# A change to a kernel

A Trainium2 kernel in Tile. Each change is traced through the code before it is run; then its result is given, and at the end why.

## The inputs

The reference program's inputs, by name, type and shape:

~~~text
x: float32 [4, 1024, 1024]
fside_BxSxS_0: float32 [4, 1024, 1024]
cond_512: float32 [4, 256]
L0_cond_w: float32 [1024]
L0_cond_u: float32 [1024]
L0_ffn_weight: float32 [1024, 1024]
L0_ffn_bias: float32 [1024]
~~~

## The kernel

This version passes the check below.

~~~python
from contextlib import ExitStack
import math
import concourse.bass as bass
import concourse.tile as tile
from concourse import mybir
from concourse.masks import make_identity
from concourse._compat import with_exitstack
F32 = mybir.dt.float32
F32R = mybir.dt.float32r
AF = mybir.ActivationFunctionType
ALU = mybir.AluOpType
AX = mybir.AxisListType
E30 = math.exp(30.0)
G_MIN = 2.0**-40
F32_MAX = 3.4028234663852886e38
@with_exitstack
def kernel_body(
    ctx: ExitStack,
    tc: tile.TileContext,
    x: bass.AP,
    kv: bass.AP,
    time_emb: bass.AP,
    w: bass.AP,
    u: bass.AP,
    weight: bass.AP,
    bias: bass.AP,
    out: bass.AP,
):
    nc = tc.nc
    P = 128
    B, T, C = x.shape
    TD = time_emb.shape[1]
    NT = T // P
    NC = C // P
    H = 512
    NH = T // H
    PER = H // P
    const = ctx.enter_context(tc.tile_pool(name="const", bufs=1))
    gpool = ctx.enter_context(tc.tile_pool(name="gpool", bufs=3 * NC))
    rows = ctx.enter_context(tc.tile_pool(name="rows", bufs=2))
    gate_rows = ctx.enter_context(tc.tile_pool(name="gate_rows", bufs=3))
    resid = ctx.enter_context(tc.tile_pool(name="resid", bufs=2))
    work = ctx.enter_context(tc.tile_pool(name="work", bufs=2))
    eu_pool = ctx.enter_context(tc.tile_pool(name="eu_pool", bufs=3))
    own = ctx.enter_context(tc.tile_pool(name="own", bufs=2))
    den_pool = ctx.enter_context(tc.tile_pool(name="den_pool", bufs=3))
    num_pool = ctx.enter_context(tc.tile_pool(name="num_pool", bufs=3))
    ps_c = ctx.enter_context(tc.tile_pool(name="ps_c", bufs=1, space=bass.MemoryType.PSUM))
    ps_k = ctx.enter_context(tc.tile_pool(name="ps_k", bufs=1, space=bass.MemoryType.PSUM))
    ps_g = ctx.enter_context(tc.tile_pool(name="ps_g", bufs=1, space=bass.MemoryType.PSUM))
    ps_o = ctx.enter_context(tc.tile_pool(name="ps_o", bufs=2, space=bass.MemoryType.PSUM))
    ps_t = ctx.enter_context(tc.tile_pool(name="ps_t", bufs=1, space=bass.MemoryType.PSUM))
    k_rows = {}
    sg_rows = {}
    x_res = {}
    x_pairs = {}
    k_ps = {}
    sg_ps = {}
    dens = {}
    nums = {}
    eus = {}
    euks = {}
    gated = {}
    inits = {}
    prods = {}
    z_sb = {}
    turned = {}
    w_rows = {}
    def log_exp_tables():
        nc.scalar.preload_act_table_set("natural_log_exp_and_others")
    def column_block(t, g):
        b, cc = divmod(g, NC)
        return t[b, :, cc * P : (cc + 1) * P].rearrange("(n p) c -> p n c", p=P)
    def load_k(g):
        t = rows.tile([P, NT, P], F32, tag="k_rows", name=f"k_rows_{g}")
        nc.sync.dma_start(out=t, in_=column_block(kv, g))
        k_rows[g] = t
    def load_gate(g):
        t = gate_rows.tile([P, NT, P], F32, tag="sg_rows", name=f"sg_rows_{g}")
        nc.sync.dma_start(out=t, in_=column_block(x, g))
        sg_rows[g] = t
    def act_gate(g):
        nc.scalar.activation(sg_rows[g], sg_rows[g], AF.Sigmoid)
    def group(q):
        b, r = divmod(q, NH * NC)
        h, oc = divmod(r, NC)
        return b, h, oc
    def pair_of(t, q):
        b, h, oc = group(q)
        return t[b, h * H : (h + 1) * H, oc * P : (oc + 2) * P].rearrange(
            "(n p) c -> p n c", p=P
        )
    def hold(q, t):
        x_pairs[q] = t
        x_res[q], x_res[q + 1] = t[:, :, :P], t[:, :, P:]
    def stage(q):
        t = resid.tile([P, PER, 2 * P], F32, tag="x_res", name=f"staged_{q}")
        hold(q, t)
    def store(q):
        nc.sync.dma_start(out=pair_of(out, q), in_=x_pairs[q])
    def add_x(b, n):
        rows = slice(2 * n * P, 2 * (n + 1) * P)
        nc.gpsimd.dma_start(
            out=out[b, rows, :], in_=x[b, rows, :], accum_op=ALU.add, max_dma_last_dim=8192
        )
    def column(tag, *shape):
        return const.tile([P, *shape], F32, tag=tag, name=tag)
    ident = column("ident", P)
    make_identity(nc, ident)
    setup = own.tile([P, T], F32, tag="euk", name="setup")
    ub_rows = setup[: 2 * NC, :P]
    w_channels = setup[:NC, H : H + P]
    ones = setup[:B, P : 2 * P]
    emb = setup[:B, 2 * P : 2 * P + TD]
    tf_col = const.tile([B, 1], F32, tag="tf_col", name="tf_col")
    tf_diag = const.tile([B, B], F32, tag="tf_diag", name="tf_diag")
    wub = column("wub", 3, NC)
    bias_col = wub[:, 2, :]
    half = column("half", B)
    neg_s = column("neg_s", B)
    ew = column("ew", NC)
    dec0 = column("dec0", NC)
    decay = column("decay", B, NC)
    gain = column("gain", B, NC)
    inv_g = column("inv_g", B, NC)
    ln_g = column("ln_g", B, NC)
    u_g = column("u_g", B, NC)
    top = column("top", B, NC)
    floor = column("floor", B, NC)
    bank = ps_c.tile([P, H], F32, tag="bank", name="bank")
    decay_ps = bank[:, : B * NC].rearrange("p (b n) -> p b n", n=NC)
    edge = column("edge", B, NC)
    def scalars_of_batches():
        nc.vector.memset(ones, 1.0)
        nc.vector.tensor_reduce(tf_col, emb, AX.X, ALU.add)
        nc.scalar.activation(tf_col, tf_col, AF.Exp, scale=-1.0)
        nc.vector.tensor_scalar(tf_col, tf_col, 1.0, F32_MAX, ALU.add, ALU.min)
        nc.vector.reciprocal(tf_col, tf_col)
        nc.vector.tensor_scalar(tf_diag, ident[:B, :B], tf_col, None, ALU.mult)
    def spread_tf():
        tf = ps_t.tile([P, B], F32, tag="turned", name="tf")
        nc.tensor.matmul(tf, ones, tf_diag, start=True, stop=True)
        return tf
    def decay_of_channels(wub_ps):
        nc.tensor.transpose(wub_ps[:, :NC], w_channels, ident[:NC, :NC])
        nc.vector.tensor_copy(wub[:, 0, :], wub_ps[:, :NC])
        nc.scalar.activation(ew, wub[:, 0, :], AF.Exp)
        nc.scalar.activation(dec0, ew, AF.Exp, scale=-1.0)
    def others_of_channels(wub_ps):
        ub = wub_ps[:, NC : 3 * NC]
        nc.tensor.transpose(ub, ub_rows, ident[: 2 * NC, : 2 * NC])
        nc.scalar.copy(wub[:, 1:, :], ub.rearrange("p (i n) -> p i n", n=NC))
    def over_batches(t):
        return t.unsqueeze(1).to_broadcast([P, B, NC])
    def scalars_of_both(tf):
        nc.vector.tensor_scalar(half, tf, 0.5, 0.5, ALU.mult, ALU.add)
        nc.vector.tensor_mul(
            decay, over_batches(dec0), half.unsqueeze(2).to_broadcast([P, B, NC])
        )
        nc.vector.tensor_copy(decay_ps, decay)
        nc.gpsimd.tensor_scalar(gain, decay, -1.0, 1.0, ALU.mult, ALU.add)
        nc.gpsimd.tensor_scalar(edge, decay, 1.0, None, ALU.add)
        nc.gpsimd.tensor_mul(gain, gain, edge)
        nc.gpsimd.tensor_scalar(gain, gain, G_MIN, None, ALU.max)
    def scalars_of_own_terms():
        nc.scalar.activation(ln_g, gain, AF.Ln)
        nc.gpsimd.tensor_sub(u_g, over_batches(wub[:, 1, :]), ln_g)
        nc.vector.reciprocal(inv_g, gain)
        nc.gpsimd.tensor_scalar(top, inv_g, E30, None, ALU.mult)
        nc.gpsimd.tensor_mul(edge, decay, inv_g)
        nc.gpsimd.tensor_scalar(floor, inv_g, 1e-8, None, ALU.mult)
    def scalars_needed_late(tf):
        nc.vector.tensor_scalar(neg_s, tf, -0.2, -0.8, ALU.mult, ALU.add)
        nc.gpsimd.tensor_scalar(neg_s, neg_s, 1.0 / C, None, ALU.mult)
    wT = const.tile([P, NC, C], F32R, tag="wT", name="wT")
    alpha = const.tile([P, NC], F32, tag="alpha", name="alpha")
    out_scale = column("out_scale", B, NC)
    shift = const.tile([P, 1], F32, tag="shift", name="shift")
    def load_weight(oc):
        wr = resid.tile([P, C], F32, tag="x_res", name=f"w_rows_{oc}")
        nc.sync.dma_start(out=wr, in_=weight[oc * P : (oc + 1) * P, :])
        w_rows[oc] = wr
    def prepare_weight(oc):
        wr = w_rows[oc]
        for h in range(NC // PER):
            tr = ps_o.tile([P, PER, P], F32, tag="po", name=f"wtr_{oc}_{h}")
            for j in range(PER):
                ic = h * PER + j
                nc.tensor.transpose(tr[:, j, :], wr[:, ic * P : (ic + 1) * P], ident)
            nc.scalar.activation(
                wT[:, h * PER : (h + 1) * PER, oc * P : (oc + 1) * P],
                tr,
                AF.Sign,
                scale=2.0**100,
                bias=shift,
            )
        nc.scalar.activation(wr, wr, AF.Abs, accum_out=alpha[:, oc : oc + 1])
    def out_scales():
        for b in range(B):
            nc.scalar.activation(
                out_scale[:, b, :], alpha, AF.Copy, scale=neg_s[:, b : b + 1]
            )
    def pe_transpose_k(g):
        kT = ps_k.tile([P, T], F32, tag="kT", name=f"kT_{g}")
        for s in range(NT):
            nc.tensor.transpose(kT[:, s * P : (s + 1) * P], k_rows[g][:, s, :], ident)
        k_ps[g] = kT
    def pe_transpose_gate(g):
        t = ps_g.tile([P, T], F32, tag="sgT", name=f"sgT_{g}")
        for s in range(NT):
            nc.tensor.transpose(t[:, s * P : (s + 1) * P], sg_rows[g][:, s, :], ident)
        sg_ps[g] = t
    def act_exponentials(g):
        b, cc = divmod(g, NC)
        den = den_pool.tile([P, T], F32, tag="den", name=f"den_{g}")
        nc.scalar.activation(den, k_ps[g], AF.Exp)
        dens[g] = den
    def act_own_exponentials(g):
        b, cc = divmod(g, NC)
        eu = eu_pool.tile([P, T], F32, tag="eu", name=f"eu_{g}")
        nc.scalar.activation(eu, k_ps[g], AF.Exp, bias=u_g[:, b, cc : cc + 1])
        eus[g] = eu
    halves = [slice(h * H, (h + 1) * H) for h in range(NH)]
    first_parts = [slice(0, H // 2), slice(H // 2, H), slice(H, T)]
    first_rows = []
    first_ps = []
    def load_first_k():
        for i, ts in enumerate(first_parts):
            t = rows.tile([P, NT, P], F32, tag="k_rows", name="k_rows_0") if i == 0 else (
                eu_pool.tile([P, NT, P], F32, tag="eu", name=f"k_rows_0_{i}")
            )
            blocks = slice(ts.start // P, ts.stop // P)
            nc.sync.dma_start(out=t[:, blocks, :], in_=column_block(kv, 0)[:, blocks, :])
            first_rows.append(t)
            if i == 0:
                nc.sync.dma_start(out=emb, in_=time_emb)
    def pe_transpose_first_k(i):
        ts = first_parts[i]
        pool, tag = (ps_k, "kT") if i == 2 else (ps_o, "po")
        t = pool.tile([P, ts.stop - ts.start], F32, tag=tag, name=f"kT_0_{i}")
        for j in range(ts.start // P, ts.stop // P):
            at = j * P - ts.start
            nc.tensor.transpose(t[:, at : at + P], first_rows[i][:, j, :], ident)
        first_ps.append(t)
    def act_first_exponentials(i):
        if i == 0:
            dens[0] = den_pool.tile([P, T], F32, tag="den", name="den_0")
        nc.scalar.activation(dens[0][:, first_parts[i]], first_ps[i], AF.Exp)
    def first_numerator(i):
        ts = first_parts[i]
        if i == 0:
            nums[0] = num_pool.tile([P, T], F32, tag="num", name="num_0")
        num = nums[0]
        nc.vector.scalar_tensor_tensor(
            num[:, ts], dens[0][:, ts], E30, first_ps[i], ALU.min, ALU.mult
        )
        nc.vector.tensor_tensor_scan(
            num[:, ts],
            decay_ps[:, 0, :1].to_broadcast([P, ts.stop - ts.start]),
            num[:, ts],
            num[:, ts.start - 1 : ts.start] if i else 0.0,
            ALU.mult,
            ALU.add,
        )
    def first_own_terms():
        eu = eu_pool.tile([P, T], F32, tag="eu", name="eu_0")
        euk = own.tile([P, T], F32, tag="euk", name="euk_0")
        eus[0], euks[0] = eu, euk
        for i, ts in enumerate(first_parts):
            nc.scalar.activation(eu[:, ts], first_ps[i], AF.Exp, bias=u_g[:, 0, :1])
            nc.vector.scalar_tensor_tensor(
                euk[:, ts], eu[:, ts], top[:, 0, :1], first_ps[i], ALU.min, ALU.mult
            )
    def pool_clamp(g):
        nc.gpsimd.tensor_scalar(dens[g], dens[g], E30, 0.0, ALU.min, ALU.max)
    def dve_numerator_terms(g):
        num = num_pool.tile([P, T], F32, tag="num", name=f"num_{g}")
        nc.vector.scalar_tensor_tensor(num, dens[g], E30, k_ps[g], ALU.min, ALU.mult)
        nums[g] = num
    def dve_own_terms(g):
        b, cc = divmod(g, NC)
        euk = own.tile([P, T], F32, tag="euk", name=f"euk_{g}")
        nc.vector.scalar_tensor_tensor(
            euk, eus[g], top[:, b, cc : cc + 1], k_ps[g], ALU.min, ALU.mult
        )
        euks[g] = euk
    def decay_row(g):
        b, cc = divmod(g, NC)
        return decay_ps[:, b, cc : cc + 1].to_broadcast([P, T])
    def forward(g, t):
        nc.vector.tensor_tensor_scan(t, decay_row(g), t, 0.0, ALU.mult, ALU.add)
    def act_edge(g, t, which):
        b, cc = divmod(g, NC)
        init = work.tile([P, 1], F32, tag=which, name=f"{which}_{g}")
        nc.scalar.activation(
            init, t[:, T - 1 :], AF.Copy, scale=edge[:, b, cc : cc + 1]
        )
        inits[g, which] = init
    def backward(g, t, which):
        back = t[:, ::-1]
        nc.vector.tensor_tensor_scan(
            back, decay_row(g), back, inits[g, which], ALU.mult, ALU.add
        )
    def dma_own_numerator(g):
        nc.gpsimd.dma_start(out=nums[g], in_=euks[g], accum_op=ALU.add)
    def dve_denominator(g, ts=slice(0, T)):
        b, cc = divmod(g, NC)
        nc.vector.scalar_tensor_tensor(
            dens[g][:, ts], eus[g][:, ts], top[:, b, cc : cc + 1], dens[g][:, ts],
            ALU.min, ALU.add,
        )
    def floor_den(g, ts=slice(0, T), engine=nc.gpsimd):
        b, cc = divmod(g, NC)
        engine.tensor_scalar(
            dens[g][:, ts], dens[g][:, ts], F32_MAX, floor[:, b, cc : cc + 1],
            ALU.min, ALU.max,
        )
    def act_log(g, ts=slice(0, T)):
        b, cc = divmod(g, NC)
        nc.scalar.activation(
            eus[g][:, ts], dens[g][:, ts], AF.Ln, scale=gain[:, b, cc : cc + 1]
        )
    def act_reciprocal(g, ts=slice(0, T)):
        b, cc = divmod(g, NC)
        rec = eus[g][:, ts]
        nc.scalar.activation(
            rec, rec, AF.Exp, scale=-1.0, bias=ln_g[:, b, cc : cc + 1]
        )
    def den_product(g, ts=slice(0, T), engine=nc.gpsimd):
        engine.tensor_mul(dens[g][:, ts], dens[g][:, ts], eus[g][:, ts])
    def num_product(g, ts=slice(0, T), engine=nc.gpsimd):
        engine.tensor_mul(nums[g][:, ts], nums[g][:, ts], eus[g][:, ts])
    def dve_newton_gate(g, ts=slice(0, T)):
        den = dens[g][:, ts]
        nc.vector.scalar_tensor_tensor(
            den, den, -2.0, sg_ps[g][:, ts], ALU.add, ALU.mult
        )
    def gated_product(g, ts=slice(0, T), engine=nc.gpsimd):
        engine.tensor_mul(nums[g][:, ts], dens[g][:, ts], nums[g][:, ts])
    def act_hi(g, h):
        t = gpool.tile([P, 2, H], F32R, tag="gated", name=f"gated_{g}_{h}")
        nc.scalar.copy(t[:, 0, :], nums[g][:, h * H : (h + 1) * H])
        gated[divmod(g, NC) + (h,)] = t
    def lo_part(g, h, engine=nc.gpsimd):
        t = gated[divmod(g, NC) + (h,)]
        engine.tensor_sub(
            t[:, 1, :], nums[g][:, h * H : (h + 1) * H], t[:, 0, :].bitcast(F32)
        )
    def pe_product(q, blocks):
        b, h, oc = group(q)
        if q not in prods:
            prods[q] = ps_o.tile([P, H], F32, tag="po", name=f"po_{q}")
        for cc in blocks:
            for i in range(2):
                nc.tensor.matmul(
                    prods[q],
                    wT[:, cc, oc * P : (oc + 1) * P],
                    gated[b, cc, h][:, i, :],
                    start=(cc == 0 and i == 0),
                    stop=(cc == NC - 1 and i == 1),
                )
    def act_scale(q):
        b, h, oc = group(q)
        one = slice(oc, oc + 1)
        z = work.tile([P, H], F32, tag="z", name=f"z_{q}")
        nc.scalar.activation(
            z, prods[q], AF.Identity, scale=out_scale[:, b, one], bias=bias_col[:, one]
        )
        z_sb[q] = z
    def pe_turn(q):
        t = ps_t.tile([P, PER, P], F32, tag="turned", name=f"turned_{q}")
        for s in range(PER):
            nc.tensor.transpose(t[:, s, :], z_sb[q][:, s * P : (s + 1) * P], ident)
        turned[q] = t
    wide = {}
    x_rows = {}
    last = B - 1
    def load_x_rows(n, pool, tag):
        t = pool.tile([P, C], F32, tag=tag, name=f"x_rows_{n}")
        nc.sync.dma_start(out=t, in_=x[last, n * P : (n + 1) * P, :])
        x_rows[n] = t
    alpha_of_rows = const.tile([NC, P], F32, tag="alpha_of_rows", name="alpha_of_rows")
    alpha_dram = nc.dram_tensor("alpha_of_last", (C,), F32, kind="Internal").ap()
    def store_alpha():
        t = ps_t.tile([NC, P], F32, tag="turned", name="alpha_turned")
        nc.tensor.transpose(t, out_scale[:, last, :], ident)
        nc.scalar.copy(alpha_of_rows, t)
        nc.sync.dma_start(
            out=alpha_dram.rearrange("(n p) -> n p", p=P), in_=alpha_of_rows
        )
    def load_along_rows(pool, tag, name, values):
        t = pool.tile([P, C], F32, tag=tag, name=name)
        nc.sync.dma_start(out=t, in_=values.unsqueeze(0).to_broadcast([P, C]))
        return t
    def open_wide(n, part):
        if n == 2:
            wide[2, 0] = ps_t.tile([P, H], F32, tag="turned", name="wide_t")
            wide[2, 1] = bank
        elif n in (0, 3, 5):
            pool, tag = (ps_g, "sgT") if n == 3 else (ps_k, "kT")
            t = pool.tile([P, 2, H], F32, tag=tag, name=f"wide_{n}")
            wide[n, 0], wide[n, 1] = t[:, 0, :], t[:, 1, :]
        else:
            t = ps_o.tile([P, H], F32, tag="po", name=f"wide_{n}_{part}")
            wide[n, part] = t
    def pe_wide_columns(t, n, cols, blocks):
        h, s = divmod(n, PER)
        for cc in blocks:
            for i in range(2):
                nc.tensor.matmul(
                    t,
                    gated[last, cc, h][:, i, s * P : (s + 1) * P],
                    wT[:, cc, cols],
                    start=(cc == 0 and i == 0),
                    stop=(cc == NC - 1 and i == 1),
                )
    def pe_wide_product(n, part, blocks):
        if (n, part) not in wide:
            open_wide(n, part)
        pe_wide_columns(wide[n, part], n, columns(part), blocks)
    def dve_add_bias(n):
        nc.vector.tensor_add(x_rows[n], x_rows[n], bias_rows)
    def columns(part):
        return slice(part * H, (part + 1) * H)
    def leave_columns(ps, n, cols):
        width = cols.stop - cols.start
        t = work.tile([P, width], F32, tag="z", name=f"wide_{n}_{cols.start}")
        nc.vector.tensor_mul(t, ps, alpha_rows[:, cols])
        xs = x_rows[n][:, cols]
        nc.vector.tensor_add(xs, xs, t)
    def leave_wide(n, part):
        leave_columns(wide[n, part], n, columns(part))
    def store_wide(n, part):
        rows = out[last, n * P : (n + 1) * P, columns(part)]
        nc.sync.dma_start(out=rows, in_=x_rows[n][:, columns(part)])
    def finish_wide(n):
        dve_add_bias(n)
        nc.sync.dma_start(out=out[last, n * P : (n + 1) * P, :], in_=x_rows[n])
    def act_leave(q):
        if q % 2 == 0:
            stage(q)
        nc.scalar.copy(x_res[q], turned[q])
        if q % 2 == 1:
            store(q - 1)
    steps = B * NC
    lag = NC + 1
    front, back = range(NC // 2), range(NC // 2, NC)
    parts = {g: [[] for _ in range(5)] for g in range(steps)}
    late = {g: [] for g in range(steps)}
    groups = NH * NC
    def pieces(qs):
        return [(q, part) for q in qs for part in (front, back)]
    def fill(g, part, items):
        for i, piece in enumerate(items):
            ahead, at = divmod(part + i, 5)
            parts[g + ahead][at].append(piece)
    for g in range(lag, 2 * NC + 1):
        for part, piece in enumerate(pieces((2 * (g - lag), 2 * (g - lag) + 1))):
            parts[g][part].append(piece)
    q, g = groups, 2 * NC
    fill(g, 4, pieces(range(q, 2 * q)))
    parts[g + 1][0] = [(q, range(NC // 2, NC - 1))]
    parts[g + 1][1].insert(0, (q, range(NC - 1, NC)))
    q, g = 2 * groups, 3 * NC
    for i in range(2):
        parts[g - 1][2 + i].append((q + i, front))
        parts[g][1 + i].append((q + i, range(NC // 2, NC - 1)))
        late[g + 1].append((q + i, range(NC - 1, NC)))
    for part, piece in enumerate(pieces((q + 2, q + 3))):
        parts[g + 1][1 + part].append(piece)
    fill(g + 2, 0, pieces(range(q + 4, q + groups)))
    adds = {g: [] for g in range(steps + 1)}
    for b in range(B - 1):
        for n in range(NT // 2):
            adds[min((b + 2) * NC + 2 * n, steps)].append((b, n))
    with tc.manual_schedule():
        nc.scalar.dma_start(out=w_channels, in_=w.rearrange("(n c) -> n c", c=P))
        log_exp_tables()
        load_first_k()
        for i, v in enumerate((u, bias)):
            nc.gpsimd.dma_start(
                out=ub_rows[i * NC : (i + 1) * NC, :],
                in_=v.rearrange("(n c) -> n c", c=P),
            )
        load_k(1)
        load_gate(0)
        load_gate(1)
        nc.vector.memset(shift, 2.0**-60)
        wub_ps = ps_g.tile([P, T], F32, tag="sgT", name="wub_ps")
        scalars_of_batches()
        decay_of_channels(wub_ps)
        pe_transpose_first_k(0)
        tf = spread_tf()
        act_first_exponentials(0)
        scalars_of_both(tf)
        pe_transpose_first_k(1)
        act_first_exponentials(1)
        pe_transpose_first_k(2)
        act_first_exponentials(2)
        others_of_channels(wub_ps)
        first_numerator(0)
        first_numerator(1)
        scalars_of_own_terms()
        first_numerator(2)
        first_own_terms()
        scalars_needed_late(tf)
        fresh, ready, scaled, leaving = [], [], [], []
        def product(pieces):
            for q, blocks in pieces:
                pe_product(q, blocks)
                if blocks[-1] == NC - 1:
                    fresh.append(q)
        def done():
            while fresh:
                ready.append(fresh.pop(0))
        def scale():
            while ready:
                scaled.append(ready.pop(0))
                act_scale(scaled[-1])
        def turn():
            if scaled:
                leaving.append(scaled.pop(0))
                pe_turn(leaving[-1])
        def leave():
            if leaving:
                act_leave(leaving.pop(0))
        for g in range(steps):
            b, cc = divmod(g, NC)
            final = g == steps - 1
            if g + 2 < steps:
                load_k(g + 2)
                load_gate(g + 2)
            else:
                load_x_rows(g + 2 - steps, rows, "k_rows")
                load_x_rows(g + 4 - steps, gate_rows, "sg_rows")
            if g < NC:
                load_weight(g)
            if final:
                alpha_rows = load_along_rows(den_pool, "den", "alpha_rows", alpha_dram)
            if g > 0:
                dve_denominator(g - 1)
                dma_own_numerator(g - 1)
            for i in adds[g]:
                add_x(*i)
            if final:
                done()
            scale()
            done()
            if g > 1:
                act_hi(g - 2, 0)
                act_hi(g - 2, 1)
            product(parts[g][0])
            if final:
                pe_wide_product(1, 1, range(NC - 3))
            turn()
            if g > 0:
                floor_den(g - 1)
            if g > 0 and g % 2:
                act_log(g - 1)
            pool_clamp(g)
            if g > 1:
                lo_part(g - 2, 0)
                lo_part(g - 2, 1)
            product(late[g][:2])
            if late[g]:
                done()
            if g > 0:
                forward(g, nums[g])
            act_edge(g, nums[g], "edge_num")
            if g > 0 and g % 2 == 0:
                act_log(g - 1)
            if g > 0:
                act_reciprocal(g - 1)
                den_product(g - 1)
            if g > 0:
                dve_own_terms(g)
            scale()
            done()
            leave()
            if 1 <= g <= NC:
                prepare_weight(g - 1)
            if g == NC:
                out_scales()
            if not final:
                pe_transpose_k(g + 1)
                product(late[g][2:])
                act_exponentials(g + 1)
                act_own_exponentials(g + 1)
            scale()
            product(parts[g][1])
            turn()
            if final:
                for part in range(2):
                    pe_wide_product(1, part, range(NC - 3, NC - 2))
                pe_wide_product(0, 0, range(NC - 2))
            backward(g, nums[g], "edge_num")
            if final:
                dma_own_numerator(g)
            if g > 0:
                num_product(g - 1)
            forward(g, dens[g])
            act_edge(g, dens[g], "edge_den")
            leave()
            done()
            scale()
            if final:
                pe_wide_product(2, 0, range(NC - 2))
            product(parts[g][2])
            if g > 0:
                dve_newton_gate(g - 1)
            if g > 0 and not final:
                gated_product(g - 1)
            gates = (g + 1, g + 2) if cc % 2 == 1 and not final else ()
            if g == 0:
                gates = (0, 1)
            for i in gates:
                act_gate(i)
            if gates:
                log_exp_tables()
            pe_transpose_gate(g)
            product(parts[g][3])
            turn()
            if parts[g][4]:
                done()
            product(parts[g][4])
            if g == steps - 2:
                pe_wide_product(1, 0, range(NC - 3))
            if final:
                gate = num_pool.tile([P, T], F32, tag="num", name="gate_of_last")
                nc.scalar.copy(gate, sg_ps[g])
                sg_ps[g] = gate
                pe_wide_product(0, 1, range(NC - 2))
            leave()
            backward(g, dens[g], "edge_den")
            if not final:
                dve_numerator_terms(g + 1)
            if g == NC:
                store_alpha()
        g = steps - 1
        bias_rows = load_along_rows(own, "euk", "bias_rows", bias)
        load_x_rows(4, gate_rows, "sg_rows")
        for i in adds[steps]:
            add_x(*i)
        for i in ((2, 1), (3, 0), (3, 1)):
            pe_wide_product(*i, range(NC - 2))
        for ts in halves:
            dve_denominator(g, ts)
        for ts in halves:
            floor_den(g, ts, nc.vector)
            act_log(g, ts)
        for ts in halves:
            act_reciprocal(g, ts)
        gated_product(g - 1, engine=nc.vector)
        for h in range(NH):
            act_hi(g - 1, h)
        for h, ts in enumerate(halves):
            den_product(g, ts, nc.vector)
            num_product(g, ts, nc.vector)
            dve_newton_gate(g, ts)
            gated_product(g, ts, nc.vector)
            act_hi(g, h)
            lo_part(g - 1, h, nc.vector)
            lo_part(g, h, nc.vector)
        for n in range(5, NT):
            load_x_rows(n, eu_pool, "eu")
        waiting = [(n, part) for n in range(4) for part in range(2)]
        for i in waiting:
            pe_wide_product(*i, range(NC - 2, NC))
        for i in waiting:
            leave_wide(*i)
        biased = iter((0, 4, 1, 5, 2, 6, 3))
        for n in range(4, NT - 1):
            for part in range(2):
                pe_wide_product(n, part, range(NC))
                if n != 5:
                    leave_wide(n, part)
                    finish_wide(next(biased))
            for part in range(2 if n == 5 else 0):
                leave_wide(n, part)
                finish_wide(next(biased))
        dve_add_bias(NT - 1)
        finish_wide(next(biased))
        n = NT - 1
        for cols, pool, tag in (
            (slice(0, H), ps_o, "po"),
            (slice(H, 3 * H // 2), ps_o, "po"),
            (slice(3 * H // 2, C), ps_k, "kT"),
        ):
            bank_of = pool.tile([P, cols.stop - cols.start], F32, tag=tag, name=f"last_{cols.start}")
            pe_wide_columns(bank_of, n, cols, range(NC))
            leave_columns(bank_of, n, cols)
            nc.sync.dma_start(
                out=out[last, n * P : (n + 1) * P, cols], in_=x_rows[n][:, cols]
            )
_INS = [
    'x', 'fside_BxSxS_0', 'cond_512', 'L0_cond_w', 'L0_cond_u', 'L0_ffn_weight', 'L0_ffn_bias'
]
_OUTS = [((4, 1024, 1024), 'float32')]
def kernel(**inputs):
    import numpy as _np
    import concourse.bacc as _bacc
    import concourse.tile as _tile
    from concourse import mybir as _mybir
    from concourse.bass_utils import run_bass_kernel_spmd as _run
    nc = _bacc.Bacc("TRN2", target_bir_lowering=False, num_devices=1)
    arrays, args = {}, []
    for name in _INS:
        a = _np.ascontiguousarray(inputs[name])
        arrays[f"in_{name}_dram"] = a
        args.append(nc.dram_tensor(f"in_{name}_dram", a.shape, _mybir.dt.from_np(a.dtype), kind="ExternalInput").ap())
    for i, (shape, dtype) in enumerate(_OUTS):
        dt = _mybir.dt.from_np(_np.dtype(dtype))
        args.append(nc.dram_tensor(f"out_{i}_dram", shape, dt, kind="ExternalOutput").ap())
    with _tile.TileContext(nc) as tc:
        kernel_body(tc, *args)
    r = _run(nc, [arrays], core_ids=[0])
    got = tuple(r.results[0][f"out_{i}_dram"] for i in range(len(_OUTS)))
    return got[0]
~~~

## The check

Each version is built for the chip and then run in the instruction-level simulator with its race detector on. The run must end, and the outputs must be finite and agree with the reference within bounds. A version can fail by a data race, a semaphore race, a deadlock, NaN or inf, wrong values, a read of memory that it has not written, or a refusal by the build. The simulator fills memory that was never written with NaN and refuses most reads of bytes that still belong to an earlier tile. Tile gives a tile its slot at its first write; tiles of one tag take their slots in the order in which the code first writes them, while other ready work may be reordered; a deadlock over slots is found when the kernel is built.

## Change 1, to the kernel above

~~~diff
--- before.py
+++ after.py
@@ -48,8 +48,7 @@
     ps_c = ctx.enter_context(tc.tile_pool(name="ps_c", bufs=1, space=bass.MemoryType.PSUM))
     ps_k = ctx.enter_context(tc.tile_pool(name="ps_k", bufs=1, space=bass.MemoryType.PSUM))
     ps_g = ctx.enter_context(tc.tile_pool(name="ps_g", bufs=1, space=bass.MemoryType.PSUM))
-    ps_o = ctx.enter_context(tc.tile_pool(name="ps_o", bufs=2, space=bass.MemoryType.PSUM))
-    ps_t = ctx.enter_context(tc.tile_pool(name="ps_t", bufs=1, space=bass.MemoryType.PSUM))
+    ps_o = ctx.enter_context(tc.tile_pool(name="ps_o", bufs=3, space=bass.MemoryType.PSUM))
     k_rows = {}
     sg_rows = {}
     x_res = {}
@@ -138,7 +137,7 @@
         nc.vector.reciprocal(tf_col, tf_col)
         nc.vector.tensor_scalar(tf_diag, ident[:B, :B], tf_col, None, ALU.mult)
     def spread_tf():
-        tf = ps_t.tile([P, B], F32, tag="turned", name="tf")
+        tf = ps_o.tile([P, B], F32, tag="po", name="tf")
         nc.tensor.matmul(tf, ones, tf_diag, start=True, stop=True)
         return tf
     def decay_of_channels(wub_ps):
@@ -368,7 +367,7 @@
         )
         z_sb[q] = z
     def pe_turn(q):
-        t = ps_t.tile([P, PER, P], F32, tag="turned", name=f"turned_{q}")
+        t = ps_o.tile([P, PER, P], F32, tag="po", name=f"turned_{q}")
         for s in range(PER):
             nc.tensor.transpose(t[:, s, :], z_sb[q][:, s * P : (s + 1) * P], ident)
         turned[q] = t
@@ -382,7 +381,7 @@
     alpha_of_rows = const.tile([NC, P], F32, tag="alpha_of_rows", name="alpha_of_rows")
     alpha_dram = nc.dram_tensor("alpha_of_last", (C,), F32, kind="Internal").ap()
     def store_alpha():
-        t = ps_t.tile([NC, P], F32, tag="turned", name="alpha_turned")
+        t = ps_o.tile([NC, P], F32, tag="po", name="alpha_turned")
         nc.tensor.transpose(t, out_scale[:, last, :], ident)
         nc.scalar.copy(alpha_of_rows, t)
         nc.sync.dma_start(
@@ -394,7 +393,7 @@
         return t
     def open_wide(n, part):
         if n == 2:
-            wide[2, 0] = ps_t.tile([P, H], F32, tag="turned", name="wide_t")
+            wide[2, 0] = ps_o.tile([P, H], F32, tag="po", name="wide_t")
             wide[2, 1] = bank
         elif n in (0, 3, 5):
             pool, tag = (ps_g, "sgT") if n == 3 else (ps_k, "kT")
@@ -462,13 +461,13 @@
     parts[g + 1][0] = [(q, range(NC // 2, NC - 1))]
     parts[g + 1][1].insert(0, (q, range(NC - 1, NC)))
     q, g = 2 * groups, 3 * NC
-    for i in range(2):
+    for i in range(3):
         parts[g - 1][2 + i].append((q + i, front))
         parts[g][1 + i].append((q + i, range(NC // 2, NC - 1)))
         late[g + 1].append((q + i, range(NC - 1, NC)))
-    for part, piece in enumerate(pieces((q + 2, q + 3))):
+    for part, piece in enumerate(pieces((q + 3, q + 4))):
         parts[g + 1][1 + part].append(piece)
-    fill(g + 2, 0, pieces(range(q + 4, q + groups)))
+    fill(g + 2, 0, pieces(range(q + 5, q + groups)))
     adds = {g: [] for g in range(steps + 1)}
     for b in range(B - 1):
         for n in range(NT // 2):
@@ -555,7 +554,7 @@
             turn()
             if g > 0:
                 floor_den(g - 1)
-            if g > 0 and g % 2:
+            if g > 0 and not adds[g]:
                 act_log(g - 1)
             pool_clamp(g)
             if g > 1:
@@ -567,7 +566,7 @@
             if g > 0:
                 forward(g, nums[g])
             act_edge(g, nums[g], "edge_num")
-            if g > 0 and g % 2 == 0:
+            if g > 0 and adds[g]:
                 act_log(g - 1)
             if g > 0:
                 act_reciprocal(g - 1)
~~~

### Trace

1. The diff, in order.
 - Pools: `ps_o` goes from 2 to 3 buffers, and `ps_t` is removed.
 - `spread_tf`, `pe_turn`, `store_alpha` and `open_wide` for n == 2 move their tiles from tag "turned" to tag "po".
 - Schedule: `range(2)` becomes `range(3)`, so product 34 also opens early. The following pieces become 35 and 36, and the fill starts at 37.
 - `act_log(g - 1)`: its early or late place now depends on `adds[g]`, not on the parity of g.

2. Names and space. The uses of `ps_t` were tf, turned, alpha_turned and wide_t, and all four are rewritten. The last loop names only `ps_o` and `ps_k`. PSUM banks: `bank` 1, kT [128,1024] fp32 2, sgT 2, po 3, which makes 8. The Trainium skill's PSUM page gives 8 banks of 2 KiB per partition, so it fits exactly. The largest po tile is 512 fp32, one bank.

3. Setup. The first writes under po are kT_0_0, tf and kT_0_1. `first_own_terms` still reads both kT parts, and `scalars_needed_late(tf)` still reads tf. Could a fourth po tile arrive before these reads? kT_0_2 is in `ps_k`, wub_ps is in `ps_g`, and the next po tile is wtr_0_0 at g = 1. Three slots suffice, and all the reads are emitted earlier.

4. Weights, g = 1..8. Each wtr tile is released by its Sign activation, two tiles per step. alpha_turned comes at the end of g = 8 and is released by `nc.scalar.copy(alpha_of_rows, t)`. No product is open then, since `lag` is 9.

5. Batches 0 and 1. The old code had at most two po and one turned tile live, so a common set of three needs no more. Checked at 16: after `[3]` 15 is finished, turned_14 is live, and `[4]` opens 16, which makes three. `leave()` then frees turned_14. Step 17 scales 15 before its next turn.

6. Is a free slot taken in any order, or must the tile three places back be free? The question matters, because turned_33 is written while po_35, three places back, is unscaled. The unchanged `gpool` code decides it. gated_28_1 is tile 57 of 24 slots, so rotation would demand tile 33, gated_16_1. In the passing version product 47 first reads that tile at `parts[30][2]`, after the ACT copy `act_hi(28, 1)`, and its PSUM slot needs an ACT scale that comes after that copy. Strict rotation would have locked there, so any free slot serves.

7. The new long-lived trio. NC = 8, groups = 16, q = 32, g = 24. Fronts of 32, 33, 34 fall at `parts[23][2..4]`, blocks 4..6 at `parts[24][1..3]`, and block 7 in `late[25]`. All three slots are held from the end of step 23 to step 25. Does anything on PE ask for po between? `parts[23][0]` finishes 31. In step 23, 30 is scaled at the start, turned after part 0, and left. 31 is scaled after the exponentials, turned after part 1, and left before part 2. `scaled` is empty when 32 opens. In step 24 each piece ends at block 6, so `fresh` stays empty and no turn occurs. There is no request.

8. Step 25. `late[25][:2]` finishes 32 and 33, `done()` moves them, and `scale()` frees both banks. `late[25][2:]` finishes 34 after `pe_transpose_k(26)`. po_35 opens (live 34, 35), then turned_32 (three). `act_leave(32)` and `act_scale(34)` leave only 35. Then 36 opens and turned_33 makes three, and `leave()` drops one. Every release is emitted before the next first write, and none depends on later PE work.

9. Tag "z" has 2 slots. z_32 and z_33 are written, and turning 32 frees one before z_34. Turning 33 precedes z_35 at the start of step 26, turning 34 precedes z_36, and turning 35 precedes z_37. In step 27, z_38 follows the turn of 36 and z_39 the turn of 37. The count never exceeds two.

10. Steps 26 to 30. The fill holds 22 pieces, from `parts[26][0]` to `parts[30][1]`. Step 26: with 36 live, 37 opens and turned_34 makes three. 36 is scaled and 34 left. At the end 38, turned_36 and 39 make three. Step 27 peaks with 40, 41 and turned_39. Step 28 peaks with 41, 42 and turned_40. Step 30 has 46, 47 and turned_45, then 47 is scaled and turned. wide_1_0 opens beside turned_47, two live, and `leave()` frees the latter. All of 32..47 are covered exactly once.

11. Operands of the moved pieces. Block 7 of batch 2 is g = 23. `act_hi(23, ...)` and `lo_part(23, ...)` are emitted in step 25 before `late[25]`. Block 6 is g = 22, written in step 24 before `parts[24][1]`. The fronts need g = 16..19, done by step 21. Later fill pieces move two places earlier but stay after step 25.

12. Accumulation of three interleaved groups. The Trainium skill's PSUM page says a `first_mm` clears written-bits over its own bank and the quadrants written. 32, 33 and 34 each own a bank, so block 4 of 32 still adds after 34 has started.

13. Step 31 and the tail. No turn is pending, since 47 has left. wide_1_0, wide_1_1 and wide_2_0 fill the three slots and stay until `leave_wide`. Nothing else asks for po before it: wide_0 is in kT, wide_3 in sgT, wide_2_1 in `bank`. wide_4_* come after the eight `leave_wide` calls in code order. wide_6_* and the two last po pieces each follow reads of earlier ones.

14. `act_log`. `adds[g]` is filled at 16, 18, ..., 30 and at 32, so only g = 2..14 even move early. The call follows `floor_den(g - 1)`, which produces its input `dens[g-1]`. `dve_denominator(g - 1)`, the last reader of `eus[g-1]`, is emitted earlier too. The Pool and DVE work it awaits does not need `act_edge(g)`, the ACT instruction now behind it. Odd steps already had this order. No Sigmoid lies between `log_exp_tables()` and the call.

15. DRAM order. Batch 1 is stored in step 23, before `adds[24]`. Batch 2 leaves in step 30, before `adds[32]`. Both stay in code order ahead of their accumulating DMA.

16. Weighing. The riskiest new access is the third accumulator, po_34, which fills the last shared slot through step 24. It closes because `scaled` is empty from the turn of 31 until `late[25]`, and `scale()` frees banks before po_35. A slot deadlock would be the remaining way to fail, but no count above exceeds three. The forecast is that the version passes.

Verdict before the run: it passes the check (chance of passing: 88 in 100).

### Result

The version passed the check.

## Why change 1 passed

A near version read memory that it had not written, or went out of bounds:

~~~text
RuntimeError: Attempt to read data for sbuf tensor gated_22_0_2513 (id: 331) accessed memory that's potentially conflicting with
  - gated_12_0_1345 (line 340, id: 197)
~~~

From that version to this one:

~~~diff
--- before.py
+++ after.py
@@ -464,5 +464,5 @@
     for i in range(3):
         parts[g - 1][2 + i].append((q + i, front))
-        parts[g][i].append((q + i, range(NC // 2, NC - 1)))
+        parts[g][1 + i].append((q + i, range(NC // 2, NC - 1)))
         late[g + 1].append((q + i, range(NC - 1, NC)))
     for part, piece in enumerate(pieces((q + 3, q + 4))):
@@ -555,5 +555,5 @@
             if g > 0:
                 floor_den(g - 1)
-            if g > 0 and g % 2:
+            if g > 0 and not adds[g]:
                 act_log(g - 1)
             pool_clamp(g)
@@ -567,5 +567,5 @@
                 forward(g, nums[g])
             act_edge(g, nums[g], "edge_num")
-            if g > 0 and g % 2 == 0:
+            if g > 0 and adds[g]:
                 act_log(g - 1)
             if g > 0:
~~~

The easiest place to break is where product 32 takes up blocks 4..6. Block 6 of batch 2 is g = 22. Step 24 emits `act_hi(g - 2, 0)`, then `product(parts[g][0])`, then `lo_part(g - 2, 0)`, and only later `product(parts[g][1])`. Each block multiplies both halves, `gated[b, cc, h][:, i, :]` for i = 0 and 1, so the tile is complete only from part 1 on. `parts[g][1 + i]` puts 32, 33 and 34 at parts 1, 2 and 3.

The near version's `parts[g][i]` puts 32 at part 0. There, half 0 of gated_22_0 is written and half 1 is not. The slot's old bytes belong to gated_12_0, which is the pair the message names. The code's emission order plus the message decide this: a read emitted before its write gets no dependency on it. The `act_log` hunks touch no gated tile.

The other risk is the shared po tag. 32, 33 and 34 hold all three slots through step 24, while `scaled` is empty and nothing turns. In step 25 `scale()` frees two before po_35. The build and the pass agree with that count.

On a chip. No chip run of this version is shown, and a pass in the simulator leaves that open.

The trace in hindsight. The forecast was right. Step 11 decided it: it places block 6's write "before `parts[24][1]`", exactly the margin the near version lacks. It did not spell out that part 0 lies between the hi and lo writes, and step 16 ranked slots above this read. Steps 7, 8 and 10 recount correctly: at most three po tiles live, 22 fill pieces ending at `parts[30][1]`. Step 6's any-free-slot reading also fits the message: gated_22_0 is tile 44 and gated_12_0 tile 24, 20 apart in a pool of 24. The pass settles the doubt about a slot deadlock.

To carry over. When matmul pieces are moved between points of a pipelined step, check that every half of each operand tile, here the `lo_part` half as well as the `act_hi` half, is emitted before the earliest piece that reads it.
